# A change to a kernel

A Trainium2 kernel in Tile. Each change is traced through the code before it is run; then its result is given, and at the end why.

## The inputs

From the reference program:

~~~python
kernel_name = 'mk_conv_preact_d2_conv_nchw96_69f851'
~~~

The reference program's inputs, by name, type and shape:

~~~text
x: float32 [32, 96, 56, 56]
L0_conv_w1: float32 [576, 96, 1, 1]
L0_conv_b1: float32 [576]
L0_conv_g1: float32 [576]
L0_conv_be1: float32 [576]
L0_conv_m1: float32 [576]
L0_conv_v1: float32 [576]
L0_conv_w2: float32 [576, 1, 3, 3]
L0_conv_b2: float32 [576]
L0_conv_g2: float32 [576]
L0_conv_be2: float32 [576]
L0_conv_m2: float32 [576]
L0_conv_v2: float32 [576]
L0_conv_w3: float32 [96, 576, 1, 1]
L0_conv_b3: float32 [96]
L0_conv_g3: float32 [96]
L0_conv_be3: float32 [96]
L0_conv_m3: float32 [96]
L0_conv_v3: float32 [96]
L1_conv_conv0_w: float32 [32, 32, 3, 3]
L1_conv_conv0_b: float32 [32]
L1_conv_conv05_w: float32 [64, 64, 1, 1]
L1_conv_conv05_b: float32 [64]
L1_conv_conv1_w: float32 [64, 64, 1, 1]
L1_conv_conv1_b: float32 [64]
L1_conv_conv2_w: float32 [96, 96, 3, 3]
L1_conv_conv2_b: float32 [96]
L1_conv_alpha_w1: float32 [8, 32]
L1_conv_alpha_b1: float32 [8]
L1_conv_alpha_w2: float32 [1, 8]
L1_conv_alpha_b2: float32 [1]
L1_conv_gfreq_w1: float32 [8, 32]
L1_conv_gfreq_b1: float32 [8]
L1_conv_gfreq_w2: float32 [128, 8]
L1_conv_gfreq_b2: float32 [128]
L1_conv_gsp_w1: float32 [8, 32]
L1_conv_gsp_b1: float32 [8]
L1_conv_gsp_w2: float32 [64, 8]
L1_conv_gsp_b2: float32 [64]
L1_conv_gfft_w1: float32 [8, 32]
L1_conv_gfft_b1: float32 [8]
L1_conv_gfft_w2: float32 [128, 8]
L1_conv_gfft_b2: float32 [128]
~~~

## The kernel

This version passes the check below. Parts that the changes do not touch are left out, as marked.

~~~python
import math
from contextlib import ExitStack
import concourse.bass as bass
import concourse.tile as tile
from concourse import bass_isa, mybir
from concourse._compat import with_exitstack
from concourse.masks import make_identity
F32 = mybir.dt.float32
F32R = mybir.dt.float32r
BF16 = mybir.dt.bfloat16
FP8 = mybir.dt.float8e4
U8 = mybir.dt.uint8
U32 = mybir.dt.uint32
AF = mybir.ActivationFunctionType
ALU = mybir.AluOpType
AX = mybir.AxisListType
PSUM = bass.MemoryType.PSUM
C, H, W = 96, 56, 56
HW = H * W
HID = 576
NB = 5
NQ = HID // 32
HH, HN = H // 2, 14 * W // 2
PQ = 30
QS = (HH + 1) * PQ + 2
NCH = 7
CR = H // NCH
CN = CR * W
G = 32
L = 57
MAGIC = 1.5 * 2.0**23
TWO_PI = 6.283185
BN_EPS = 1e-5
SLACK = 0.3
GO_F, GO_T, GO_S, NGO = 0, 64, 128, 160
GI_FR, GI_FI, GI_S, GI_TR, GI_TI = 160, 288, 416, 544, 672
NG = 800
def blk(b):
    return 128 if b < NB - 1 else HID - 128 * (NB - 1)
def view(ap, offset, dims):
    return bass.AP(ap.tensor, ap.offset + offset, [list(ap.ap[0])] + [list(d) for d in dims])
class Step:
    def __init__(self, run, key=None, after=(), psum=None, until=None, **work):
        self.run, self.key, self.after, self.work = run, key, dict(after), work
        self.psum, self.until = psum, until
def arrange(streams, loose, buffers, lead, B):
    free = {"pe": 0.0}
    done = {}
# ... lines 49 to 53 left out
    def ready(x):
        return max([done[k] + lag for k, lag in x.after.items()], default=0.0)
    def stages(x):
        t = ready(x)
        if x.psum:
            t = max(t, held[x.psum][0])
        for eng, w in x.work.items():
            t = max(t, free.get(eng, 0.0))
            yield eng, t, t + w
            t += w
    def settle(x):
        lacking = [k for k in x.after if k not in done]
        if lacking:
            asleep.setdefault(lacking[0], []).append(x)
        else:
            awake.append(x)
    def issue(x):
        end = ready(x)
        for eng, t, end in list(stages(x)):
            free[eng] = end
            if x.psum and eng == x.until:
                held[x.psum] = held[x.psum][1:] + [end]
        x.run()
        if x.key is not None:
            done[x.key] = end
            for y in asleep.pop(x.key, []):
                settle(y)
# ... lines 81 to 95 left out
        _, _, n = min(options)
# ... lines 97 to 101 left out
def block_kernel(ctx: ExitStack, tc: tile.TileContext, out: bass.AP, a: dict):
    nc = tc.nc
    x_in = a["x"]
    B = x_in.shape[0]
    cp = ctx.enter_context(tc.tile_pool(name="const", bufs=1))
    xp = ctx.enter_context(tc.tile_pool(name="xp", bufs=3))
    p2 = ctx.enter_context(tc.tile_pool(name="p2", bufs=2))
    ps0 = ctx.enter_context(tc.tile_pool(name="ps0", bufs=2, space=PSUM))
    ps1 = ctx.enter_context(tc.tile_pool(name="ps1", bufs=4, space=PSUM))
    dp = ctx.enter_context(tc.tile_pool(name="dram", bufs=2, space=bass.MemoryType.DRAM))
    def bank(pool, name):
        return pool.tile([128, 512], F32, tag="bank", name=name)
    def pair(name):
        return ps0.tile([128, 2, 512], F32, tag="pair", name=name)
    xts = {}
    def load(i):
        xt = xp.tile([C, HW], F32, tag="x", name=f"x{i}")
        src = x_in[i].rearrange("c h w -> c (h w)")
        for at in range(0, HW, 2 * HN):
            nc.sync.dma_start(out=xt[:, at : at + 2 * HN], in_=src[:, at : at + 2 * HN])
        xts[i] = xt
    load(0)
    def const(name, eng=nc.scalar):
        src = a[name]
        t = cp.tile(list(src.shape), F32, tag=name, name=name)
        eng.dma_start(out=t, in_=src)
        return t
    gmat = const("gmat")
    with tc.tile_pool(name="prep", bufs=1) as pp:
        def load_tmp(name):
            src = a[name]
            t = pp.tile(list(src.shape), F32, tag=name, name=name)
            nc.scalar.dma_start(out=t, in_=src)
            return t
        def quantise(w, p, name, dst=None):
            nc.scalar.activation(w, w, AF.Tanh)
            mx = pp.tile([p, 1], F32, tag=f"mx{name}", name=f"mx{name}")
            nc.vector.tensor_reduce(mx, w, AX.X, ALU.max, apply_absolute_value=True)
            am = pp.tile([p, 1], F32, tag=f"am{name}", name=f"am{name}")
            nc.gpsimd.partition_all_reduce(am, mx, p, bass_isa.ReduceOp.max)
            rc = pp.tile([p, 1], F32, tag=f"rc{name}", name=f"rc{name}")
            nc.vector.tensor_scalar(am, am, 2.0, None, ALU.mult)
            nc.vector.reciprocal(rc, am)
            nc.vector.tensor_scalar(w, w, rc, 0.5, ALU.mult, ALU.add)
            nc.vector.tensor_scalar(w, w, 15.0, MAGIC, ALU.mult, ALU.add)
            nc.vector.tensor_scalar(w, w, MAGIC, 2.0, ALU.subtract, ALU.mult)
            nc.vector.tensor_scalar(w, w, 15.0, None, ALU.subtract)
            if dst is not None:
                nc.vector.tensor_copy(dst, w, saturate=False)
        w1 = cp.tile([C, 128 * NB], F32R, tag="w1r", name="w1r")
        nc.vector.memset(w1[:, HID:].bitcast(F32), 0.0)
        quantise(load_tmp("w1"), C, "1", w1[:, :HID])
        w2 = load_tmp("w2")
        quantise(w2, 128, "2")
        nc.vector.tensor_tensor(w2, w2, load_tmp("mask2"), ALU.mult)
        w3 = cp.tile([128, NB * C], FP8, tag="w3q", name="w3q")
        quantise(load_tmp("w3"), 128, "3", w3)
        eye = load_tmp("eye16")
        dw = []
        for g in range(NQ):
            d = cp.tile([128, 4, 64], FP8, tag=f"dw{g}", name=f"dw{g}")
            nc.vector.tensor_tensor(
                view(d.rearrange("p s m -> p (s m)"), 0, [[64, 4], [4, 16], [1, 4]]),
                view(w2, 16 * g, [[4, 4], [0, 16], [1, 4]]),
                view(eye, 0, [[0, 4], [1, 16], [0, 4]]),
                ALU.mult,
                saturate=False,
            )
            dw.append(d)
        v5 = load_tmp("vec576")
        v4 = load_tmp("vec32")
        v3 = load_tmp("vec96")
        def batchnorm(v, p, at, n, name):
            col = lambda k: v[:, at + k * n : at + (k + 1) * n]
            s = cp.tile([p, n], F32, tag=f"s{name}", name=f"s{name}")
            o = cp.tile([p, n], F32, tag=f"o{name}", name=f"o{name}")
            nc.vector.tensor_scalar(s, col(4), BN_EPS, None, ALU.add)
            nc.scalar.activation(s, s, AF.Sqrt)
            nc.vector.reciprocal(s, s)
            nc.vector.tensor_tensor(s, s, col(1), ALU.mult)
            nc.vector.tensor_tensor(o, col(0), col(3), ALU.subtract)
            nc.vector.tensor_tensor(o, o, s, ALU.mult)
            nc.vector.tensor_tensor(o, o, col(2), ALU.add)
            return s, o
        A1, B1 = batchnorm(v5, 128, 0, NB, "1")
        nc.vector.tensor_scalar(A1, A1, 16.0, None, ALU.mult)
        nc.vector.tensor_scalar(B1, B1, 16.0 * 15.0, 7.5, ALU.mult, ALU.add)
        A2, B2 = batchnorm(v4, 128, 0, NQ, "2")
# ... lines 190 to 193 left out
        def signed(name, factor):
            w = const(name)
            f = load_tmp(factor)
            nc.vector.tensor_tensor(w, w, f, ALU.mult)
            return w
        raw = load_tmp("wc")
        wc = cp.tile([C, 6, 3 * C], F32, tag="wcw", name="wcw")
        tap = lambda k: raw[:, 3 * C * k : 3 * C * (k + 1)]
        sm = pp.tile([C, 3 * C], F32, tag="wsum", name="wsum")
        nc.vector.tensor_scalar(wc[:, 0, :], tap(0), 1.0 / 4, None, ALU.mult)
        nc.gpsimd.tensor_copy(wc[:, 5, :], tap(2))
        nc.vector.tensor_tensor(sm, tap(0), tap(2), ALU.add)
        for k, op in ((1, ALU.add), (2, ALU.subtract)):
            nc.vector.tensor_tensor(wc[:, k, :], sm, tap(1), op)
            nc.vector.tensor_scalar(wc[:, k, :], wc[:, k, :], -1.0 / 6, None, ALU.mult)
# ... lines 209 to 213 left out
        bias1 = signed("bias1", "bcoef1")
        cw2 = signed("cw2", "coef2")
    p1 = ctx.enter_context(tc.tile_pool(name="p1", bufs=1))
    p3 = ctx.enter_context(tc.tile_pool(name="p3", bufs=3))
    ident32 = const("ident32")
    e2t, e2 = const("e2t"), const("e2")
    ee = const("ee")
# ... lines 221 to 227 left out
    mhalf = cp.tile([C, 1], F32, tag="mhalf", name="mhalf")
    nc.vector.memset(mhalf, -0.5)
    hids = []
    for k in range(2):
        t = cp.tile([128, 128], F32, tag=f"hid{k}", name=f"hid{k}")
        nc.gpsimd.memset(t, 0.0)
        nc.gpsimd.memset(t[G : G + 1], 1.0)
        hids.append(t)
    q1s = []
    for k in range(2):
        t = cp.tile([128, 4, QS], FP8, tag=f"q1s{k}", name=f"q1s{k}")
# ... lines 239 to 241 left out
    for b in range(NB):
        t = cp.tile([128, 4, 2 * HN], FP8, tag=f"q2_{b}", name=f"q2_{b}")
# ... lines 244 to 246 left out
    s0 = cp.tile([128, QS], F32, tag="s0", name="s0")
    nc.gpsimd.memset(s0, 0.0)
    cat = cp.tile([C, H + 2, W + 2], F32, tag="cat", name="cat")
    nc.gpsimd.memset(cat, 0.0)
    def group_stats(s, stats, name):
        def first():
            mv = p2.tile([C, 2], F32, tag="mv", name=f"mv{name}")
            st = p2.tile([C, 4], F32, tag="st", name=f"st{name}")
            mean, rstd, gap, d = (st[:, k : k + 1] for k in range(4))
            s["mean"], s["rstd"], s["gap"], s["dev"] = mean, rstd, gap, d
            nc.vector.bn_aggr(mv, stats().rearrange("p c s -> p (c s)"))
            pm = bank(ps1, f"pm{name}")
            nc.tensor.matmul(pm[:C, 0:1], gmat, mv[:, 0:1], start=True, stop=True)
            nc.vector.tensor_copy(mean, pm[:C, 0:1])
            nc.vector.tensor_tensor(d, mv[:, 0:1], mean, ALU.subtract)
            s["t"] = p2.tile([C, 1], F32, tag="gt", name=f"gt{name}")
            nc.vector.scalar_tensor_tensor(s["t"], d, d, mv[:, 1:2], ALU.mult, ALU.add)
        def second():
            pv = bank(ps1, f"pv{name}")
            nc.tensor.matmul(pv[:C, 0:1], gmat, s["t"], start=True, stop=True)
            ve = p2.tile([C, 1], F32, tag="ve", name=f"ve{name}")
            nc.vector.tensor_scalar(ve, pv[:C, 0:1], 1e-5, None, ALU.add)
            nc.gpsimd.tensor_tensor(s["rstd"], ve, mhalf, ALU.pow)
            nc.vector.tensor_tensor(s["gap"], s["dev"], s["rstd"], ALU.mult)
        return first, second
    def quant_act(ps, scale, offset, dst, whole):
        nc.scalar.activation(dst, ps, AF.Relu, bias=offset, scale=scale)
        w = whole.bitcast(U32)
        nc.vector.tensor_scalar(w, w, 4, 0x0F0F0F0F, ALU.logical_shift_right, ALU.bitwise_and)
    stats2 = {}
    loose = []
    def layer0(i):
        s = {"d": {}}
        def parity(u, half=None):
            if half is None:
                return view(xts[i], W * (u // 2) + u % 2, [[2 * W, HH], [2, HH]])
            return view(xts[i], W * (u // 2) + u % 2 + 2 * W * 14 * half, [[2 * W, 14], [2, HH]])
        first, second = group_stats(s, lambda: s["bn"], f"a{i}")
        def count(j):
            if j == 0:
                s["bn"] = p2.tile([C, NCH, 6], F32, tag="bn", name=f"bn{i}")
            nc.vector.bn_stats(s["bn"][:, j, :], xts[i][:, j * CN : (j + 1) * CN])
        def norm():
            mean, rstd = s["mean"], s["rstd"]
            stats2[i] = p2.tile([C, 8, 6], F32, tag="bn2", name=f"bn2{i}")
            ab = p2.tile([C, 2], F32, tag="ab", name=f"ab{i}")
            nc.vector.tensor_scalar(ab[:, 0:1], rstd, 1.0, None, ALU.add)
            nc.vector.tensor_scalar(ab[:, 1:2], mean, rstd, None, ALU.mult)
            nc.vector.tensor_tensor(ab[:, 1:2], B3, ab[:, 1:2], ALU.subtract)
            s["ab"] = ab
            s["hi"] = p1.tile([C, 4, 2 * HN], F32R, tag="hi", name=f"hi{i}")
            s["lo"] = p1.tile([C, 4, 2 * HN], F32R, tag="lo", name=f"lo{i}")
        def split(u):
            v = p1.tile([C, 2 * HN], F32, tag="v", name=f"v{i}_{u}")
            nc.vector.tensor_scalar(
                v.rearrange("p (h w) -> p h w", w=HH), parity(u), s["mean"], s["rstd"], ALU.subtract, ALU.mult
            )
            nc.scalar.copy(s["hi"][:, u, :], v)
            nc.gpsimd.tensor_tensor(s["lo"][:, u, :], v, s["hi"][:, u, :].bitcast(F32), ALU.subtract)
            if u == 3:
                nc.gpsimd.tensor_scalar(xts[i], xts[i], s["ab"][:, 0:1], s["ab"][:, 1:2], ALU.mult, ALU.add)
        def expand(b, u):
            k = blk(b)
            ps = pair(f"pe{i}_{b}_{u}")
            for half in range(2):
                for n, part in enumerate((s["hi"], s["lo"])):
                    nc.tensor.matmul(
                        ps[:, half, :HN],
                        w1[:, 128 * b : 128 * (b + 1)],
                        part[:, u, HN * half : HN * (half + 1)],
                        start=(n == 0),
                        stop=(n == 1),
                    )
            q = q1s[(NB * i + b) % 2]
            q = q[:k, u, :]
            dst = view(q.bitcast(U8), PQ * (u // 2) + u % 2, [[14 * PQ, 2], [PQ, 14], [1, HH]])
            src = ps[:k, :, :HN].rearrange("p a (h w) -> p a h w", w=HH)
            quant_act(src, A1[:k, b : b + 1], B1[:k, b : b + 1], dst, q)
        def leave(b, u):
            n = blk(b) // 32
            if u == 0:
                s["sd", b] = dp.tile([4, 16, 2 * n, QS], FP8, tag=f"sd{n}", name=f"sd{i}_{b}")
            q = q1s[(NB * i + b) % 2]
            nc.sync.dma_start(out=s["sd", b][u], in_=q[: blk(b), u, :])
        def enter(b, h):
            d = p3.tile([128, 4, QS], FP8, tag="d", name=f"d{i}_{b}_{h}")
            n = 4 * QS - 4
            src = s["sd", b][:, :, 4 * h : 4 * (h + 1), :].rearrange("u c g n -> (u c) (g n)")[:, :n]
            src = bass.AP(src.tensor, src.offset, [list(src.ap[0]), [1, 2], [1, n]])
            nc.sync.dma_start(out=d.rearrange("p g n -> p (g n)")[:, :n], in_=src)
            for g in range(2):
                s["d"][b, 2 * h + g] = d[:, 2 * g : 2 * g + 2, :]
        def depthwise(b, g):
            n = 4 * b + g
            ps = pair(f"pd{i}_{n}")
            for half in range(2):
                for y in range(2):
                    for t in range(2):
                        nc.tensor.matmul(
                            ps[64 * t : 64 * (t + 1), half, :HN],
                            dw[n][:, 2 * t + y, :],
                            view(s["d"][b, g][:, t, :], PQ * (14 * half + y), [[PQ, 14], [1, HH]]),
                            start=(y == 0),
                            stop=(y == 1),
                        )
            q = p3.tile([128, 2 * HN], FP8, tag="q2s", name=f"q2s{i}_{n}")
            quant_act(ps[:, :, :HN], A2[:, n : n + 1], B2[:, n : n + 1], q.bitcast(U8).rearrange("p (a n) -> p a n", n=HN), q)
            s["q", b, g] = q
        def leave2(b, g):
            n = blk(b) // 32
            if g == 0:
                s["gd", b] = dp.tile([n, 32, 4, 2 * HN], FP8, tag=f"gd{n}", name=f"gd{i}_{b}")
            nc.sync.dma_start(out=s["gd", b][g], in_=s["q", b, g])
        def enter2(b):
            nc.sync.dma_start(out=q2[b][: blk(b)], in_=s["gd", b].rearrange("g c u n -> (g c) u n"))
        def project(u):
            ps = pair(f"pp{i}_{u}")
            for half in range(2):
                for b in range(NB):
                    nc.tensor.matmul(
                        ps[:C, half, :HN],
                        w3[:, b * C : (b + 1) * C],
                        q2[b][:, u, HN * half : HN * (half + 1)],
                        start=(b == 0),
                        stop=(b == NB - 1),
                    )
            for half in range(2):
                part = parity(u, half)
                src = ps[:C, half, :HN].rearrange("p (h w) -> p h w", w=HH)
                nc.vector.scalar_tensor_tensor(part, src, A3, part, ALU.mult, ALU.add)
        def stats(j):
            nc.vector.bn_stats(stats2[i][:, j, :], xts[i][:, j * 392 : (j + 1) * 392])
        groups_of = lambda b: range(blk(b) // 32)
        K = lambda *k: (i,) + k
# ... lines 381 to 396 left out
        deep = [
            [
# ... lines 399 to 407 left out
                )
                for g in groups_of(b)
            ]
            for b in range(NB)
        ]
        tail = [
            Step(lambda u=u: project(u), after={K("in2", NB - 1): 2.6}, psum="pair", until="dve", pe=1.75, dve=1.25) for u in range(4)
        ]
        tail += [Step(lambda j=j: stats(j), K("stats", j), dve=0.55) for j in range(8)]
        q = list(body[0])
        for b in range(1, NB):
            q += body[b] + deep[b - 1]
        for b in range(NB):
            loose.extend([Step(lambda b=b, u=u: leave(b, u), K("out", b, u), {K("e", b, u): 0.0}, sp=0.6) for u in range(4)])
            for h in range(blk(b) // 64):
                loose.append(Step(lambda b=b, h=h: enter(b, h), K("in", b, h), {K("out", b, 3): 2.3}, sp=0.6))
            for g in groups_of(b):
                loose.append(Step(lambda b=b, g=g: leave2(b, g), K("out2", b, g), {K("w", b, g): 0.0}, sp=0.6))
            last = K("out2", b, blk(b) // 32 - 1)
            loose.append(Step(lambda b=b: enter2(b), K("in2", b), {last: 2.3}, sp=0.6))
        return head, q + deep[NB - 1] + tail
    def layer1(i):
        s = {}
        first, second = group_stats(s, lambda: stats2[i], f"b{i}")
        def norm():
            mean, rstd = s["mean"], s["rstd"]
            s["F"] = p1.tile([G * 3 + 2, HW], F32, tag="F", name=f"F{i}")
            nc.vector.tensor_scalar(
                s["F"][2 * G : 3 * G], xts[i][G : 2 * G], mean[G : 2 * G], rstd[G : 2 * G], ALU.subtract, ALU.mult
            )
        def leave_x(g):
            if g == 0:
                s["xd"] = dp.tile([G, HW], F32, tag="xd", name=f"xd{i}")
            nc.sync.dma_start(out=s["xd"][16 * g : 16 * (g + 1)], in_=s["F"][2 * G + 16 * g : 2 * G + 16 * (g + 1)])
        def enter_x(g):
            if g == 0:
                s["xh"] = p1.tile([2 * H, G // 2, W], F32, tag="h", name=f"xh{i}")
            for q in range(2):
                c = 16 * g + 8 * q
                src = s["xd"][c : c + 8].rearrange("c (h w) -> h c w", w=W)
                nc.sync.dma_start(out=s["xh"][H * q : H * (q + 1), 8 * g : 8 * (g + 1), :], in_=src)
        def norm1():
            mean, rstd = s["mean"], s["rstd"]
            s["T"] = p1.tile([128, HW], F32, tag="torus", name=f"torus{i}")
            nc.vector.tensor_scalar(s["T"][:G], xts[i][2 * G :], mean[2 * G :], rstd[2 * G :], ALU.subtract, ALU.mult)
        def norm0(u):
            mean, rstd = s["mean"], s["rstd"]
            nc.vector.tensor_scalar(
                view(s0[32 * u : 32 * u + 32], PQ * (u // 2) + u % 2, [[PQ, HH], [1, HH]]),
                view(xts[i][:G], W * (u // 2) + u % 2, [[2 * W, HH], [2, HH]]),
                mean[:G],
                rstd[:G],
                ALU.subtract,
                ALU.mult,
            )
        def hidden():
            ph = bank(ps1, f"ph{i}")
            nc.tensor.matmul(ph[:G, 0:1], mw1, s["gap"], start=True, stop=True)
            hid = hids[i % 2]
            nc.scalar.activation(hid[:G], view(ph[:G], 0, [[0, 128]]), AF.Relu, bias=mb1, scale=1.0)
            s["hid"] = hid
        def gate_row():
            hid = s["hid"]
            pg = bank(ps1, f"pg{i}")
            nc.tensor.matmul(pg[:, :NGO], hid, mw2[:, :NGO], start=True, stop=True)
            s["outer"] = p2.tile([128, NGO], F32, tag="outer", name=f"outer{i}")
            nc.scalar.activation(s["outer"], pg[:, :NGO], AF.Copy, scale=hid[:, 0:1])
            pa = bank(ps1, f"pa{i}")
            nc.tensor.matmul(pa[: 2 * L, 0:1], mwa, hid[:, 0:1], start=True, stop=True)
            s["al"] = p2.tile([2 * L, 1], F32, tag="al", name=f"al{i}")
            nc.scalar.activation(s["al"], pa[: 2 * L, 0:1], AF.Sigmoid, bias=mba, scale=1.0)
        def gates():
# ... lines 480 to 486 left out
            sg = p1.tile([128, 288], F32, tag="sg", name=f"sg{i}")
            nc.scalar.activation(sg, po[:, 0:288], AF.Sigmoid)
            tmp = p1.tile([128, 256], F32, tag="gtmp", name=f"gtmp{i}")
# ... lines 490 to 496 left out
            g1 = p2.tile([128, 64], F32, tag="g1", name=f"g1{i}")
            nc.vector.tensor_reduce(g1, view(tmp, 0, [[4, 64], [1, 4]]), AX.X, ALU.add)
            nc.vector.tensor_tensor(g1, g1, bias1, ALU.add)
            tm2 = p1.tile([128, 128], F32, tag="gtmp", name=f"gtm2{i}")
# ... lines 501 to 506 left out
            g2 = p2.tile([128, 32], F32, tag="g2", name=f"g2{i}")
            nc.vector.tensor_reduce(g2, view(tm2, 0, [[4, 32], [1, 4]]), AX.X, ALU.add)
            g0 = p1.tile([128, 512], F32, tag="g0", name=f"g0{i}")
# ... lines 510 to 514 left out
            tab = p2.tile([2 * L, 4, L], F32, tag="tab", name=f"tab{i}")
            rnd = p1.tile([2 * L, 4 * L], F32, tag="gtmp", name=f"rnd{i}")
# ... lines 517 to 524 left out
        def forward_h(g):
            if g == 0:
                s["u"] = p1.tile([2 * W, 16, L], F32, tag="u", name=f"u{i}")
            ps = bank(ps1, f"pf{i}_{g}")
            for k in range(4):
                c = 2 * (4 * g + k)
                lhs = s["xh"][:, c : c + 2, :].rearrange("p c w -> p (c w)")
                nc.tensor.matmul(ps[: 2 * W, 2 * L * k : 2 * L * (k + 1)], lhs, e2t, start=True, stop=True)
            dst = s["u"][:, 8 * g : 8 * g + 8, :].rearrange("p k l -> p (k l)")
            nc.scalar.copy(dst, ps[: 2 * W, : 8 * L])
        def forward_w(g):
            if g == 0:
                s["cs"] = p1.tile([2 * L, 17, 2, L], F32, tag="cs", name=f"cs{i}")
# ... lines 538 to 541 left out
            U = ps[: 2 * L, : 8 * L].rearrange("p (k l) -> p k l", l=L)
# ... lines 543 to 547 left out
        def inverse_w(g):
            if g == 0:
                s["v"] = p1.tile([2 * L, 17, 2 * W], F32, tag="u", name=f"v{i}")
            n = 4 if g < 4 else 1
            ps = bank(ps1, f"pi{i}_{g}")
            for k in range(n):
                lhs = s["cs"][:, 4 * g + k].rearrange("p q l -> p (q l)")
                nc.tensor.matmul(ps[: 2 * L, 2 * W * k : 2 * W * (k + 1)], lhs, e2, start=True, stop=True)
            dst = s["v"][:, 4 * g : 4 * g + n, :].rearrange("p k w -> p (k w)")
            nc.scalar.copy(dst, ps[: 2 * L, : 2 * W * n])
        def inverse_h(g):
            if g == 0:
                s["pq"] = p1.tile([2 * H, G + 1, W], F32, tag="h", name=f"pq{i}")
# ... lines 561 to 571 left out
        def leave_pq(g):
            n = 16 if g < 2 else 1
            s["pd", g] = dp.tile([2 * H, n, W], F32, tag=f"pd{g}", name=f"pd{i}_{g}")
            nc.sync.dma_start(out=s["pd", g], in_=s["pq"][:, 16 * g : 16 * g + n, :])
        def enter_pq(g):
            n = 16 if g < 2 else 1
            for q in range(2):
                at = G * q + 16 * g if g < 2 else 3 * G + q
                nc.sync.dma_start(
                    out=s["F"][at : at + n].rearrange("c (h w) -> c h w", w=W),
                    in_=s["pd", g][H * q : H * (q + 1)].rearrange("h c w -> c h w"),
                )
        def rows(j):
            return slice(1 + CR * j, 1 + CR * (j + 1))
        def mix_f(h):
            sq = p1.tile([128, 2, HN], F32, tag="Z", name=f"sq{i}_{h}")
# ... lines 588 to 604 left out
        def transpose(g):
            if g == 0:
                s["xt"] = p1.tile([2 * W, H // 2, G], F32, tag="xt", name=f"xt{i}")
            ps = bank(ps1, f"pt{i}_{g}")
            for k in range(14):
                at = (28 * g + 2 * k) * W
                nc.tensor.transpose(ps[: 2 * W, G * k : G * (k + 1)], s["T"][:G, at : at + 2 * W], ident32)
            dst = s["xt"][:, 14 * g : 14 * g + 14, :].rearrange("p k c -> p (k c)")
            nc.vector.tensor_copy(dst, ps[: 2 * W, : 14 * G])
# ... lines 614 to 628 left out
        def reverse(q):
            src, dst = s["T"][: 2 * G], s["T"][2 * G :]
            if q == 0:
                nc.gpsimd.tensor_copy(dst[:, 0:1], src[:, 0:1])
                nc.gpsimd.tensor_copy(dst[:, 1:W], view(src, W - 1, [[-1, W - 1]]))
                nc.gpsimd.tensor_copy(view(dst, W, [[W, H - 1]]), view(src, HW - W, [[-W, H - 1]]))
            h = max(14 * q, 1)
            n = 14 * q + 14 - h
            nc.scalar.copy(
                view(dst, W * h + 1, [[W, n], [1, W - 1]]), view(src, W * (H - h) + W - 1, [[-W, n], [-1, W - 1]])
            )
# ... lines 640 to 656 left out
        def spatial(half):
            ps = bank(ps1, f"ps{i}_{half}")
            for t in range(4):
                nc.tensor.matmul(
                    ps[:, :HN],
                    s["g0"][:, 128 * t : 128 * (t + 1)],
                    view(s0, PQ * (14 * half + t // 2) + t % 2, [[PQ, 14], [1, HH]]),
                    start=(t == 0),
                    stop=(t == 3),
                )
            for u in range(4):
                dst = view(
                    cat.rearrange("p h w -> p (h w)")[2 * G : C],
                    (W + 2) * (1 + 28 * half + u // 2) + 1 + u % 2,
                    [[2 * (W + 2), 14], [2, HH]],
                )
                src = ps[32 * u : 32 * u + 32, :HN].rearrange("p (h w) -> p h w", w=HH)
                nc.scalar.activation(dst, src, AF.Identity, bias=b0[2 * G : C], scale=1.0)
        catf = cat.rearrange("p h w -> p (h w)")
        def winograd(half, part):
            if part == 0:
                s["V", half] = p1.tile([C, 6, 7 * (W + 2)], F32, tag=("torus", "F")[half], name=f"V{i}_{half}")
                s["T"] = p1.tile([C, 4, 7 * (W + 2)], F32, tag="cs", name=f"T{i}_{half}")
            V, T = s["V", half], s["T"]
            pitch = W + 2
            d = lambda j: view(catf, pitch * (28 * half + j), [[4 * pitch, 7], [1, pitch]])
            rows3 = lambda t: t.rearrange("p (q w) -> p q w", w=pitch)
            t = lambda k: T[:, k, :]
            v = lambda k: V[:, k, :]
            def stt(o, a, f, b):
                nc.vector.scalar_tensor_tensor(o, a, f, b, ALU.mult, ALU.add)
            def tt(o, a, b, op=ALU.subtract):
                nc.vector.tensor_tensor(o, a, b, op)
            if part == 0:
                stt(rows3(t(0)), d(2), -4.0, d(4))
                stt(rows3(t(1)), d(1), -4.0, d(3))
                tt(v(1), t(0), t(1), ALU.add)
                tt(v(2), t(0), t(1))
            elif part == 1:
                tt(rows3(t(2)), d(4), d(2))
                tt(rows3(t(3)), d(3), d(1))
                stt(v(3), t(3), 2.0, t(2))
                stt(v(4), t(3), -2.0, t(2))
            else:
                tt(rows3(t(0)), d(0), d(2))
                stt(v(0), t(0), 4.0, t(2))
                tt(rows3(t(1)), d(5), d(3))
                stt(v(5), t(3), -4.0, t(1))
        def final(half, k):
            V = s["V", half][:, k, :].rearrange("p (q w) -> p q w", w=W + 2)
            ps = bank(ps1, f"pc{i}_{half}_{k}")
            for dx in range(3):
                nc.tensor.matmul(
                    ps[:C, :HN],
                    wc[:, k, C * dx : C * (dx + 1)],
                    V[:, :, dx : dx + W],
                    start=(dx == 0),
                    stop=(dx == 2),
                )
            m = ps[:C, :HN]
            if k in (1, 3):
                if k == 1:
                    s["mc"] = p1.tile([C, 2, HN], F32, tag="xt", name=f"mc{i}_{half}")
                c = s["mc"][:, k // 2, :]
                if k == 1:
                    nc.scalar.activation(c, m, AF.Identity, bias=bc, scale=1.0)
                else:
                    nc.scalar.copy(c, m)
                s["m"] = c
                return
            def row(j):
                return view(xts[i], W * (28 * half + j), [[4 * W, 7], [1, W]])
            t3 = lambda t: t.rearrange("p (q w) -> p q w", w=W)
            def add(j, t):
                nc.vector.tensor_tensor(row(j), row(j), t3(t), ALU.add)
            if k in (2, 4):
                if k == 2:
                    s["md"] = p1.tile([C, 4, HN], F32, tag="cs", name=f"md{i}_{half}")
                ad = s["md"][:, k - 2 : k, :]
                nc.vector.tensor_tensor(ad[:, 0, :], s["m"], m, ALU.add)
                nc.vector.tensor_tensor(ad[:, 1, :], s["m"], m, ALU.subtract)
            if k == 4:
                a, b, c, e = (s["md"][:, q, :] for q in range(4))
                y = p1.tile([C, 2, HN], F32, tag="Z", name=f"my{i}_{half}")
                for j, (f, u, v) in ((1, (2.0, e, b)), (2, (4.0, c, a))):
                    nc.vector.scalar_tensor_tensor(y[:, j - 1, :], u, f, v, ALU.mult, ALU.add)
                    add(j, y[:, j - 1, :])
                nc.vector.tensor_tensor(a, a, c, ALU.add)
                nc.vector.scalar_tensor_tensor(b, e, 8.0, b, ALU.mult, ALU.add)
                add(0, a)
                add(3, b)
            if k in (0, 5):
                j = 0 if k == 0 else 3
                nc.vector.tensor_tensor(row(j), row(j), t3(m), ALU.add)
        def store(half):
            dst = out[i].rearrange("c h w -> c (h w)")
            for at in range(4 * HN * half, 4 * HN * (half + 1), 2 * HN):
                nc.sync.dma_start(out=dst[:, at : at + 2 * HN], in_=xts[i][:, at : at + 2 * HN])
        def each(w, f, n):
            return [(w, lambda k=k: f(k)) for k in range(n)]
        K = lambda *k: (i, 1) + k
        S = Step
        q = [
            S(first, K("first"), {(i, "stats", 7): 0.3}, pe=0.2, dve=1.2),
            S(second, K("second"), {K("first"): 0.3}, pe=0.2, dve=0.4),
            S(norm, K("norm"), {K("second"): 1.2, (i - 1, 1, "c", 1, 5): 0.0} if i else {K("second"): 1.2}, dve=1.9),
            S(norm1, K("norm1"), dve=1.9),
            S(hidden, K("hidden"), {K("second"): 1.2}, pe=0.3, act=0.3),
        ]
        q += [S(lambda u=u: norm0(u), K("norm0"), dve=0.7) for u in range(4)]
# ... lines 767 to 822 left out
def _eigenvectors(n):
# ... lines 824 to 828 left out
    S = s[idx] + np.diag(np.fft.fft(s).real)
    r = n // 2
    P = np.zeros((n, n))
# ... lines 832 to 839 left out
    CS = P @ S @ P.T
# ... lines 841 to 847 left out
    E = np.zeros((n, n + 1))
# ... lines 849 to 851 left out
def _constants():
# ... lines 853 to 859 left out
    E = np.fft.fftshift(_eigenvectors(H), axes=1)
    e57 = np.zeros((L, W), f)
    e57[:55], e57[56] = E[:55], E[55]
    k["e2"], k["e2t"] = np.kron(np.eye(2), e57).astype(f), np.kron(np.eye(2), e57.T).astype(f)
    col = e57.astype(np.float64).sum(1)
    k["ee"] = np.tile(np.outer(col, col), (2, 1)).astype(f)
    n = np.arange(W)
    ker = np.zeros(W)
    ker[1::2] = 2.0 / W / np.tan(np.pi * n[1::2] / W)
    hil = ker[(n[:, None] - n[None, :]) % W]
    k["hil2"] = np.kron(np.eye(2), hil.T).astype(f)
    pat = np.zeros((128, W))
    pat[0, 0] = 1.0
    kk = np.arange(1, W // 2)
    pat[1] = -(2.0 / W) * np.sin(2 * np.pi * kk[:, None] * n / W).sum(0)
    k["pat"] = pat.astype(f)
    l = np.arange(L)
    sums = np.tile(l[:, None] + l[None, :], (2, 1))
    k["freq"] = np.concatenate([0.5 * sums, 0.5 * sums, 0.25 * sums, 0.25 * sums], axis=1).astype(f)
    k["turn"] = np.tile(np.array([0.25, 0.0, 0.25, 0.0]), (2 * L, 1)).astype(f)
    k["eye16"] = np.tile(np.repeat(np.eye(16, dtype=f), 2, axis=0), (4, 1))
    k["mask2"] = _taps(np.ones((HID, 3, 3), f))
    rr, ir, ri, ii = np.eye(4) / 2
    coef1 = np.zeros((4, 32, 2, 32, 4))
    for row, (re, im) in ((0, (rr - ii, ri + ir)), (1, (-ri - ir, rr - ii)), (2, (rr + ii, ir - ri))):
        coef1[row, :, 0], coef1[row, :, 1] = re, im
    k["coef1"] = coef1.reshape(128, 256).astype(f)
    bco = np.zeros((128, 2, 32))
    bco[96] = 1.0 / W
    bco[97, 0], bco[97, 1] = -1.0 / W, 1.0 / W
    k["bcoef1"] = bco.reshape(128, 64).astype(f)
    coef2 = np.zeros((4, 32, 32, 4))
    for rep, c in enumerate((rr + ii, ri - ir, rr - ii, ri + ir)):
        coef2[rep] = c
    k["coef2"] = coef2.reshape(128, 128).astype(f)
    return perm, k
def _groups():
    import numpy as np
    rows = []
    for b in range(NB):
        n = blk(b) // 32
        rows += [128 * b + 2 * n * np.arange(16)[None, :] + 2 * g + np.arange(2)[:, None] for g in range(n)]
    return np.stack(rows).reshape(NQ, 32)
def _rows():
    return _groups().reshape(-1)
def _taps(w):
    import numpy as np
    t = np.zeros((4, 16, 2, NQ, 2, 2, 4), np.float32)
    w = w[_groups()].reshape(NQ, 2, 16, 3, 3).transpose(2, 0, 1, 3, 4)
    for u in range(4):
        for sh in range(4):
            for o in range(4):
                dy = 2 * (sh // 2) - u // 2 - o // 2
                dx = 2 * (sh % 2) - u % 2 - o % 2
                if abs(dy) <= 1 and abs(dx) <= 1:
                    t[u, :, sh % 2, :, :, sh // 2, o] = w[:, :, :, dy + 1, dx + 1]
    return t.reshape(128, NQ * 16)
def _dense_taps(w):
    import numpy as np
    t = np.zeros((4, G, 4, 4, G), np.float32)
    for u in range(4):
        for sh in range(4):
            for o in range(4):
                dy = 2 * (sh // 2) - u // 2 - o // 2
                dx = 2 * (sh % 2) - u % 2 - o % 2
                if abs(dy) <= 1 and abs(dx) <= 1:
                    t[u, :, sh, o] = w[:, :, dy + 1, dx + 1].T
    return t.reshape(128, 512)
def _layout(inputs):
    import numpy as np
    f = np.float32
    perm, k = _constants()
    g0 = lambda n: np.asarray(inputs["L0_conv_" + n])
    g1 = lambda n: np.asarray(inputs["L1_conv_" + n])
    def hidden(v):
        p = np.zeros((NB * 128,) + v.shape[1:], f)
        p[:HID] = v
        return np.moveaxis(p.reshape((NB, 128) + v.shape[1:]), 0, 1)
    k["x"] = np.asarray(inputs["x"])
    k["w1"] = g0("w1")[:, :, 0, 0].T
    k["w2"] = _taps(g0("w2")[:, 0])
    k["w3"] = hidden(g0("w3")[:, _rows(), 0, 0].T).reshape(128, NB * C)
    names = ("b", "g", "be", "m", "v")
    k["vec576"] = np.stack([hidden(g0(n + "1")) for n in names], axis=1).reshape(128, 5 * NB)
    by32 = lambda v: np.repeat(v[_groups()].T, 4, axis=0)
    k["vec32"] = np.stack([by32(g0(n + "2")) for n in names], axis=1).reshape(128, 5 * NQ)
    k["vec96"] = np.stack([g0(n) for n in ("b3", "g3", "be3", "m3", "v3")], axis=1)
    def by_parts(w):
        return w[:, :, 0, 0].reshape(2, G, 2, G).transpose(3, 1, 2, 0).reshape(G, G, 4)
    cw1 = np.zeros((4, 32, 2, 32, 4), f)
    cw1[:] = by_parts(g1("conv05_w"))[None, :, None]
    k["cw1"] = cw1.reshape(128, 256)
    b = g1("conv05_b").reshape(2, G)
    bias1 = np.zeros((128, 2, 32), f)
    bias1[96], bias1[97] = b, b[::-1]
    k["bias1"] = bias1.reshape(128, 64)
    k["cw2"] = np.tile(by_parts(g1("conv1_w"))[None], (4, 1, 1, 1)).reshape(128, 128)
    k["bias2"] = np.zeros((128, G), f)
    k["bias2"][:2] = g1("conv1_b").reshape(2, G)
    mlps = ("alpha", "gfreq", "gsp", "gfft")
    start = {"alpha": G, "gfreq": G, "gsp": 0, "gfft": 2 * G}
# ... lines 961 to 972 left out
    for name, lo, hi, to in at:
# ... lines 974 to 980 left out
    k["mba"] = np.tile(g1("alpha_b2")[None], (2 * L, 1))
    k["w0p"] = _dense_taps(g1("conv0_w"))
    k["b0"] = np.tile(g1("conv0_b"), 3)[:, None]
# ... lines 984 to 986 left out
def kernel(**inputs):
# ... lines 988 to 992 left out
    for name, v in _layout(inputs).items():
        v = np.ascontiguousarray(v)
        arrays[f"in_{name}_dram"] = v
        args[name] = nc.dram_tensor(f"in_{name}_dram", v.shape, mybir.dt.from_np(v.dtype), kind="ExternalInput").ap()
    out = nc.dram_tensor("out_0_dram", arrays["in_x_dram"].shape, F32, kind="ExternalOutput").ap()
# ... lines 998 to 1002 left out
~~~

## The check

Each version is built for the chip and then run in the instruction-level simulator with its race detector on. The run must end, and the outputs must be finite and agree with the reference within bounds. A version can fail by a data race, a semaphore race, a deadlock, NaN or inf, wrong values, a read of memory that it has not written, or a refusal by the build. The simulator fills memory that was never written with NaN and refuses most reads of bytes that still belong to an earlier tile. Tile gives a tile its slot at its first write; tiles of one tag take their slots in the order in which the code first writes them, while other ready work may be reordered; a deadlock over slots is found when the kernel is built.

## Change 1, to the kernel above

~~~diff
--- before.py
+++ after.py
@@ -156,14 +156,14 @@
         nc.vector.tensor_tensor(w2, w2, load_tmp("mask2"), ALU.mult)
         w3 = cp.tile([128, NB * C], FP8, tag="w3q", name="w3q")
         quantise(load_tmp("w3"), 128, "3", w3)
-        eye = load_tmp("eye16")
+        eye = load_tmp("eye8")
         dw = []
         for g in range(NQ):
-            d = cp.tile([128, 4, 64], FP8, tag=f"dw{g}", name=f"dw{g}")
+            d = cp.tile([128, 4, 32], FP8, tag=f"dw{g}", name=f"dw{g}")
             nc.vector.tensor_tensor(
-                view(d.rearrange("p s m -> p (s m)"), 0, [[64, 4], [4, 16], [1, 4]]),
-                view(w2, 16 * g, [[4, 4], [0, 16], [1, 4]]),
-                view(eye, 0, [[0, 4], [1, 16], [0, 4]]),
+                view(d.rearrange("p s m -> p (s m)"), 0, [[32, 4], [4, 8], [1, 4]]),
+                view(w2, 16 * g, [[4, 4], [0, 8], [1, 4]]),
+                view(eye, 0, [[0, 4], [1, 8], [0, 4]]),
                 ALU.mult,
                 saturate=False,
             )
@@ -214,7 +214,8 @@
         bias1 = signed("bias1", "bcoef1")
         cw2 = signed("cw2", "coef2")
     p1 = ctx.enter_context(tc.tile_pool(name="p1", bufs=1))
-    p3 = ctx.enter_context(tc.tile_pool(name="p3", bufs=3))
+    p4 = ctx.enter_context(tc.tile_pool(name="p4", bufs=2))
+    p3 = ctx.enter_context(tc.tile_pool(name="p3", bufs=2))
     ident32 = const("ident32")
     e2t, e2 = const("e2t"), const("e2")
     ee = const("ee")
@@ -269,9 +270,10 @@
             nc.gpsimd.tensor_tensor(s["rstd"], ve, mhalf, ALU.pow)
             nc.vector.tensor_tensor(s["gap"], s["dev"], s["rstd"], ALU.mult)
         return first, second
-    def quant_act(ps, scale, offset, dst, whole):
+    def levels(ps, scale, offset, dst):
         nc.scalar.activation(dst, ps, AF.Relu, bias=offset, scale=scale)
-        w = whole.bitcast(U32)
+    def integers(q):
+        w = q.bitcast(U32)
         nc.vector.tensor_scalar(w, w, 4, 0x0F0F0F0F, ALU.logical_shift_right, ALU.bitwise_and)
     stats2 = {}
     loose = []
@@ -318,45 +320,55 @@
                         stop=(n == 1),
                     )
             q = q1s[(NB * i + b) % 2]
-            q = q[:k, u, :]
-            dst = view(q.bitcast(U8), PQ * (u // 2) + u % 2, [[14 * PQ, 2], [PQ, 14], [1, HH]])
+            dst = view(q[:k, u, :].bitcast(U8), PQ * (u // 2) + u % 2, [[14 * PQ, 2], [PQ, 14], [1, HH]])
             src = ps[:k, :, :HN].rearrange("p a (h w) -> p a h w", w=HH)
-            quant_act(src, A1[:k, b : b + 1], B1[:k, b : b + 1], dst, q)
-        def leave(b, u):
+            levels(src, A1[:k, b : b + 1], B1[:k, b : b + 1], dst)
+            if u % 2:
+                integers(q[:k, u - 1 : u + 1, :].rearrange("p u n -> p (u n)"))
+        def leave(b, r):
             n = blk(b) // 32
-            if u == 0:
-                s["sd", b] = dp.tile([4, 16, 2 * n, QS], FP8, tag=f"sd{n}", name=f"sd{i}_{b}")
+            if r == 0:
+                s["sd", b] = dp.tile([4, 8, 4 * n, QS], FP8, tag=f"sd{n}", name=f"sd{i}_{b}")
             q = q1s[(NB * i + b) % 2]
-            nc.sync.dma_start(out=s["sd", b][u], in_=q[: blk(b), u, :])
+            dst = s["sd", b][2 * r : 2 * r + 2].rearrange("u c g n -> (c g) u n")
+            nc.sync.dma_start(out=dst, in_=q[: blk(b), 2 * r : 2 * r + 2, :])
         def enter(b, h):
-            d = p3.tile([128, 4, QS], FP8, tag="d", name=f"d{i}_{b}_{h}")
-            n = 4 * QS - 4
-            src = s["sd", b][:, :, 4 * h : 4 * (h + 1), :].rearrange("u c g n -> (u c) (g n)")[:, :n]
-            src = bass.AP(src.tensor, src.offset, [list(src.ap[0]), [1, 2], [1, n]])
-            nc.sync.dma_start(out=d.rearrange("p g n -> p (g n)")[:, :n], in_=src)
+            d = p4.tile([128, 8, QS], FP8, tag="d", name=f"d{i}_{b}_{h}")
+            n = 8 * QS - 32
+            src = s["sd", b][:, :, 8 * h : 8 * (h + 1), :].rearrange("u c g n -> (u c) (g n)")[:, :n]
+            flat = d.rearrange("p g n -> p (g n)")[:, :n]
+            (pitch, _), row = flat.ap
+            for y in range(2):
+                part = bass.AP(src.tensor, src.offset + PQ * y, [list(src.ap[0]), [1, 2], [1, n]])
+                dst = bass.AP(flat.tensor, flat.offset + pitch * y, [[2 * pitch, 64], list(row)])
+                nc.sync.dma_start(out=dst, in_=part)
             for g in range(2):
-                s["d"][b, 2 * h + g] = d[:, 2 * g : 2 * g + 2, :]
+                s["d"][b, 2 * h + g] = d[:, 4 * g : 4 * g + 4, :]
         def depthwise(b, g):
             n = 4 * b + g
             ps = pair(f"pd{i}_{n}")
             for half in range(2):
-                for y in range(2):
-                    for t in range(2):
-                        nc.tensor.matmul(
-                            ps[64 * t : 64 * (t + 1), half, :HN],
-                            dw[n][:, 2 * t + y, :],
-                            view(s["d"][b, g][:, t, :], PQ * (14 * half + y), [[PQ, 14], [1, HH]]),
-                            start=(y == 0),
-                            stop=(y == 1),
-                        )
-            q = p3.tile([128, 2 * HN], FP8, tag="q2s", name=f"q2s{i}_{n}")
-            quant_act(ps[:, :, :HN], A2[:, n : n + 1], B2[:, n : n + 1], q.bitcast(U8).rearrange("p (a n) -> p a n", n=HN), q)
-            s["q", b, g] = q
-        def leave2(b, g):
+                for t in range(4):
+                    nc.tensor.matmul(
+                        ps[32 * t : 32 * (t + 1), half, :HN],
+                        dw[n][:, t, :],
+                        view(s["d"][b, g][:, t, :], PQ * 14 * half, [[PQ, 14], [1, HH]]),
+                        start=True,
+                        stop=True,
+                    )
+            if g % 2 == 0:
+                s["q", b, g // 2] = p3.tile([128, 2, 2 * HN], FP8, tag="q2s", name=f"q2s{i}_{n}")
+            q = s["q", b, g // 2]
+            dst = q[:, g % 2, :].bitcast(U8).rearrange("p (a n) -> p a n", n=HN)
+            levels(ps[:, :, :HN], A2[:, n : n + 1], B2[:, n : n + 1], dst)
+            if g % 2:
+                integers(q.rearrange("p g n -> p (g n)"))
+        def leave2(b, h):
             n = blk(b) // 32
-            if g == 0:
+            if h == 0:
                 s["gd", b] = dp.tile([n, 32, 4, 2 * HN], FP8, tag=f"gd{n}", name=f"gd{i}_{b}")
-            nc.sync.dma_start(out=s["gd", b][g], in_=s["q", b, g])
+            dst = s["gd", b][2 * h : 2 * h + 2].rearrange("g c u n -> (c u) g n")
+            nc.sync.dma_start(out=dst, in_=s["q", b, h])
         def enter2(b):
             nc.sync.dma_start(out=q2[b][: blk(b)], in_=s["gd", b].rearrange("g c u n -> (g c) u n"))
         def project(u):
@@ -418,12 +430,12 @@
         for b in range(1, NB):
             q += body[b] + deep[b - 1]
         for b in range(NB):
-            loose.extend([Step(lambda b=b, u=u: leave(b, u), K("out", b, u), {K("e", b, u): 0.0}, sp=0.6) for u in range(4)])
+            loose.extend([Step(lambda b=b, r=r: leave(b, r), K("out", b, r), {K("e", b, 2 * r + 1): 0.0}, sp=0.6) for r in range(2)])
             for h in range(blk(b) // 64):
-                loose.append(Step(lambda b=b, h=h: enter(b, h), K("in", b, h), {K("out", b, 3): 2.3}, sp=0.6))
-            for g in groups_of(b):
-                loose.append(Step(lambda b=b, g=g: leave2(b, g), K("out2", b, g), {K("w", b, g): 0.0}, sp=0.6))
-            last = K("out2", b, blk(b) // 32 - 1)
+                loose.append(Step(lambda b=b, h=h: enter(b, h), K("in", b, h), {K("out", b, 1): 2.3}, sp=1.1))
+            for h in range(blk(b) // 64):
+                loose.append(Step(lambda b=b, h=h: leave2(b, h), K("out2", b, h), {K("w", b, 2 * h + 1): 0.0}, sp=0.6))
+            last = K("out2", b, blk(b) // 64 - 1)
             loose.append(Step(lambda b=b: enter2(b), K("in2", b), {last: 2.3}, sp=0.6))
         return head, q + deep[NB - 1] + tail
     def layer1(i):
@@ -674,34 +686,30 @@
                 nc.scalar.activation(dst, src, AF.Identity, bias=b0[2 * G : C], scale=1.0)
         catf = cat.rearrange("p h w -> p (h w)")
         def winograd(half, part):
+            pitch = W + 2
+            n = 7 * pitch
             if part == 0:
-                s["V", half] = p1.tile([C, 6, 7 * (W + 2)], F32, tag=("torus", "F")[half], name=f"V{i}_{half}")
-                s["T"] = p1.tile([C, 4, 7 * (W + 2)], F32, tag="cs", name=f"T{i}_{half}")
-            V, T = s["V", half], s["T"]
-            pitch = W + 2
-            d = lambda j: view(catf, pitch * (28 * half + j), [[4 * pitch, 7], [1, pitch]])
-            rows3 = lambda t: t.rearrange("p (q w) -> p q w", w=pitch)
-            t = lambda k: T[:, k, :]
-            v = lambda k: V[:, k, :]
+                s["V", half] = p1.tile([C, 6, n], F32, tag=("torus", "F")[half], name=f"V{i}_{half}")
+                s["T"] = p1.tile([C, 4, n], F32, tag="cs", name=f"T{i}_{half}")
+                s["U"] = p1.tile([C, 7, 2 * pitch], F32, tag="Z", name=f"U{i}_{half}")
+            V, T, U = s["V", half], s["T"], s["U"]
+            d = lambda j, m: view(catf, pitch * (28 * half + j), [[4 * pitch, 7], [1, m * pitch]])
+            d4 = lambda j: view(catf, pitch * (28 * half + j), [[4 * pitch, 7], [pitch, 4], [1, pitch]])
             def stt(o, a, f, b):
                 nc.vector.scalar_tensor_tensor(o, a, f, b, ALU.mult, ALU.add)
-            def tt(o, a, b, op=ALU.subtract):
-                nc.vector.tensor_tensor(o, a, b, op)
             if part == 0:
-                stt(rows3(t(0)), d(2), -4.0, d(4))
-                stt(rows3(t(1)), d(1), -4.0, d(3))
-                tt(v(1), t(0), t(1), ALU.add)
-                tt(v(2), t(0), t(1))
+                stt(U, d(1, 2), -4.0, d(3, 2))
+                for k, op in ((1, ALU.add), (2, ALU.subtract)):
+                    v = V[:, k, :].rearrange("p (q w) -> p q w", w=pitch)
+                    nc.vector.tensor_tensor(v, U[:, :, pitch:], U[:, :, :pitch], op)
             elif part == 1:
-                tt(rows3(t(2)), d(4), d(2))
-                tt(rows3(t(3)), d(3), d(1))
-                stt(v(3), t(3), 2.0, t(2))
-                stt(v(4), t(3), -2.0, t(2))
+                by_row = view(T.rearrange("p k n -> p (k n)"), 0, [[pitch, 7], [n, 4], [1, pitch]])
+                nc.vector.tensor_tensor(by_row, d4(2), d4(0), ALU.subtract)
+                stt(V[:, 3, :], T[:, 1, :], 2.0, T[:, 2, :])
+                stt(V[:, 4, :], T[:, 1, :], -2.0, T[:, 2, :])
             else:
-                tt(rows3(t(0)), d(0), d(2))
-                stt(v(0), t(0), 4.0, t(2))
-                tt(rows3(t(1)), d(5), d(3))
-                stt(v(5), t(3), -4.0, t(1))
+                ends = view(V.rearrange("p k n -> p (k n)"), 0, [[5 * n, 2], [1, n]])
+                stt(ends, T[:, 0:2, :], -4.0, T[:, 2:4, :])
         def final(half, k):
             V = s["V", half][:, k, :].rearrange("p (q w) -> p q w", w=W + 2)
             ps = bank(ps1, f"pc{i}_{half}_{k}")
@@ -724,30 +732,27 @@
                     nc.scalar.copy(c, m)
                 s["m"] = c
                 return
-            def row(j):
-                return view(xts[i], W * (28 * half + j), [[4 * W, 7], [1, W]])
-            t3 = lambda t: t.rearrange("p (q w) -> p q w", w=W)
-            def add(j, t):
-                nc.vector.tensor_tensor(row(j), row(j), t3(t), ALU.add)
+            def rows(j, m=1):
+                return view(xts[i], W * (28 * half + j), [[4 * W, 7], [2 * W, m], [1, W]])
+            def twice(t):
+                return view(t, 0, [[W, 7], [0, 2], [1, W]])
+            once = lambda t: t.rearrange("p (q w) -> p q w", w=W)
             if k in (2, 4):
                 if k == 2:
                     s["md"] = p1.tile([C, 4, HN], F32, tag="cs", name=f"md{i}_{half}")
                 ad = s["md"][:, k - 2 : k, :]
                 nc.vector.tensor_tensor(ad[:, 0, :], s["m"], m, ALU.add)
                 nc.vector.tensor_tensor(ad[:, 1, :], s["m"], m, ALU.subtract)
-            if k == 4:
-                a, b, c, e = (s["md"][:, q, :] for q in range(4))
-                y = p1.tile([C, 2, HN], F32, tag="Z", name=f"my{i}_{half}")
-                for j, (f, u, v) in ((1, (2.0, e, b)), (2, (4.0, c, a))):
-                    nc.vector.scalar_tensor_tensor(y[:, j - 1, :], u, f, v, ALU.mult, ALU.add)
-                    add(j, y[:, j - 1, :])
-                nc.vector.tensor_tensor(a, a, c, ALU.add)
-                nc.vector.scalar_tensor_tensor(b, e, 8.0, b, ALU.mult, ALU.add)
-                add(0, a)
-                add(3, b)
+                if k == 2:
+                    for q in range(2):
+                        nc.vector.tensor_tensor(rows(q, 2), rows(q, 2), twice(ad[:, q, :]), ALU.add)
+                else:
+                    nc.vector.tensor_tensor(rows(0), rows(0), once(ad[:, 0, :]), ALU.add)
+                    for r, f in ((1, 2.0), (2, 4.0), (3, 8.0)):
+                        nc.vector.scalar_tensor_tensor(rows(r), once(ad[:, r % 2, :]), f, rows(r), ALU.mult, ALU.add)
             if k in (0, 5):
                 j = 0 if k == 0 else 3
-                nc.vector.tensor_tensor(row(j), row(j), t3(m), ALU.add)
+                nc.vector.tensor_tensor(rows(j), rows(j), once(m), ALU.add)
         def store(half):
             dst = out[i].rearrange("c h w -> c (h w)")
             for at in range(4 * HN * half, 4 * HN * (half + 1), 2 * HN):
@@ -877,7 +882,7 @@
     sums = np.tile(l[:, None] + l[None, :], (2, 1))
     k["freq"] = np.concatenate([0.5 * sums, 0.5 * sums, 0.25 * sums, 0.25 * sums], axis=1).astype(f)
     k["turn"] = np.tile(np.array([0.25, 0.0, 0.25, 0.0]), (2 * L, 1)).astype(f)
-    k["eye16"] = np.tile(np.repeat(np.eye(16, dtype=f), 2, axis=0), (4, 1))
+    k["eye8"] = np.tile(np.repeat(np.eye(8, dtype=f), 4, axis=0), (4, 1))
     k["mask2"] = _taps(np.ones((HID, 3, 3), f))
     rr, ir, ri, ii = np.eye(4) / 2
     coef1 = np.zeros((4, 32, 2, 32, 4))
@@ -898,21 +903,19 @@
     rows = []
     for b in range(NB):
         n = blk(b) // 32
-        rows += [128 * b + 2 * n * np.arange(16)[None, :] + 2 * g + np.arange(2)[:, None] for g in range(n)]
+        rows += [128 * b + 4 * n * np.arange(8)[None, :] + 4 * g + np.arange(4)[:, None] for g in range(n)]
     return np.stack(rows).reshape(NQ, 32)
-def _rows():
-    return _groups().reshape(-1)
 def _taps(w):
     import numpy as np
-    t = np.zeros((4, 16, 2, NQ, 2, 2, 4), np.float32)
-    w = w[_groups()].reshape(NQ, 2, 16, 3, 3).transpose(2, 0, 1, 3, 4)
+    t = np.zeros((4, 8, 4, NQ, 4, 4), np.float32)
+    w = w[_groups()].reshape(NQ, 4, 8, 3, 3).transpose(2, 0, 1, 3, 4)
     for u in range(4):
         for sh in range(4):
             for o in range(4):
                 dy = 2 * (sh // 2) - u // 2 - o // 2
                 dx = 2 * (sh % 2) - u % 2 - o % 2
                 if abs(dy) <= 1 and abs(dx) <= 1:
-                    t[u, :, sh % 2, :, :, sh // 2, o] = w[:, :, :, dy + 1, dx + 1]
+                    t[u, :, 2 * (sh % 2) + sh // 2, :, :, o] = w[:, :, :, dy + 1, dx + 1]
     return t.reshape(128, NQ * 16)
 def _dense_taps(w):
     import numpy as np
@@ -938,7 +941,7 @@
     k["x"] = np.asarray(inputs["x"])
     k["w1"] = g0("w1")[:, :, 0, 0].T
     k["w2"] = _taps(g0("w2")[:, 0])
-    k["w3"] = hidden(g0("w3")[:, _rows(), 0, 0].T).reshape(128, NB * C)
+    k["w3"] = hidden(g0("w3")[:, _groups().reshape(-1), 0, 0].T).reshape(128, NB * C)
     names = ("b", "g", "be", "m", "v")
     k["vec576"] = np.stack([hidden(g0(n + "1")) for n in names], axis=1).reshape(128, 5 * NB)
     by32 = lambda v: np.repeat(v[_groups()].T, 4, axis=0)
~~~

### Trace

1. Hunks in order, without judgement.
- `eye16` becomes `eye8`, and each `dw{g}` goes from [128,4,64] to [128,4,32] with a new product view.
- A pool `p4` (bufs=2) is added, and `p3` drops from 3 bufs to 2.
- `quant_act` is split into `levels` (ScalarE) and `integers` (VectorE).
- `expand` runs `integers` over two parities at odd u. `leave` moves two parities per DMA, and `sd` is [4,8,4n,QS].
- `enter` fills d [128,8,QS] with two DMAs on alternate partitions.
- `depthwise` uses four M=32 matmuls per half. `q2s` is [128,2,784], and `leave2` moves two groups.
- The loose steps are re-keyed.
- `winograd` gains U (tag "Z"), and T (tag "cs") is first written in part 1.
- `final` accumulates straight into `xts` and drops y.
- `eye8`, `_groups`, `_taps` and the w3 order change on the host.

2. Product view. The column of w2 is 16g+4t+o, from `view(w2, 16 * g, [[4, 4], [0, 8], [1, 4]])`. `_taps` ends as (128, NQ*16) with trailing axes (NQ, 4 t, 4 o), so it agrees. The partition is u*32+c*4+s, and `np.repeat(np.eye(8), 4, axis=0)` tiled 4 times gives one-hot c there. So dw[p, t, 4c+o] is the tap for channel (t,c).

3. `expand`. For u=0 only `levels` runs; for u=1 `integers` takes q[:k,0:2,:], which is 1744 bytes or 436 words. For u=2,3 the offset is 1744, a multiple of 4. Would a byte be shifted twice? Every data byte is rewritten by `levels` before its one shift. Padding keeps 0 under the shift if it starts at 0, but its initialisation is in left-out lines that the diff does not touch. `leave(b, r)` follows `K("e", b, 2 * r + 1)`, the step that runs `integers`.

4. `leave`. With n=4, blk=128: "(c g)" is 8*16=128 rows of pitch QS, matching q[:128]. With n=2 it is 8*8=64. Channel = 4n*c + g. `_groups` has 4n*c + 4g + t, so group g holds t=0..3; this agrees with d[:, 4g:4g+4].

5. `enter`, in numbers: QS = 29*30+2 = 872 and n = 6976-32 = 6944. The largest source index is 30+1+6943 = 6974, inside 6976. The source has 32 rows × 2 shifts and the destination 64 partitions, at 2*(2*uc+sx)+y = 4uc+2sx+y. `_taps` puts the tap at `2 * (sh % 2) + sh // 2`, which is 2sx+sy. They agree.

The last slot starts at 7*872 = 6104 and has 840 written bytes. The matmul's last read is 420+390+27 = 837, so it is covered. Partition y=0 takes even rows and y=1 odd rows; all 128 are written before the matmul through tracked dependencies.

Is the partition step of two legal? It sits in dim 0, and the Trainium skill's DMA page says the DGE takes the partition from dim 0 only; it sets no unit-step rule for DMA.

6. `depthwise`. Outputs start at 0, 32, 64, 96, legal column positions by the Trainium skill's TensorE page. Each matmul has start and stop true in its own quadrant. The Trainium skill's PSUM page makes clearing go by bank × quadrant, so no group loses bits. K=128 now holds all four shifts, so no accumulation over y is needed. Output partition is 32t+4c+o = 4(8t+c)+o. `by32` repeats `_groups` rows four times, with index 8t+c: same order. `"g c u n -> (c u) g n"` uses 4c+u, and w3 follows `_groups().reshape(-1)`. Closed.

7. q2s life. g=0 makes the tile and g=1 finishes it; `integers` covers 1568 bytes. `leave2(b, 0)` waits for "w",b,1. For blk=64 there is one h, and `last` is "out2",b,0. With two slots, tile h+2 waits on the DMA of tile h, which needs only earlier depthwise steps. No cycle.

8. d life. Two slots of 6976 bytes. enter(b+1,0) waits for depthwise on d(b,0), and that depends on nothing later. No cycle there either. "out" keys now end at 1; the printed user of key 3 was changed too. Whether body or deep lines name key 3 is left out.

9. Space. d grows 10464 to 13952, q2s 2352 to 3136, dw falls by 18*128 = 2304, and "Z" rises from 3136 to 3248. Net growth is about 2.1 KiB, less any other p3 tag losing a buffer. The total cannot be formed because tiles are left out. This stays a modest risk.

10. `winograd` algebra. U = [d3-4d1, d4-4d2]; V1 is the sum and V2 is second minus first, as before. T[k] = d(k+2)-d(k). V3 = 2T1+T2, V4 = -2T1+T2, V0 = -4T0+T2 = 4(d0-d2)+(d4-d2), V5 = -4T1+T3. All equal the old values. The last row read is 28+24+5 = 57, inside 58.

11. Slot order of "cs". T is now first written in part 1, while md is first written at k=2. Could md take the only slot first? If final(half,2) preceded winograd(half,1) in code, md would be held until k=4, which needs V4 and so T: a cycle. The step order is in left-out lines, so this cannot be settled. U on "Z" is used inside part 0 alone and replaces y, so it adds no held slot across parts.

12. `final`. With a=m1+m2, b=m1-m2: k=2 adds a to rows 0,2 and b to rows 1,3. k=4 adds c to row 0, 2e to 1, 4c to 2, 8e to 3, where `ad[:, r % 2, :]` gives e for odd r and c for 2. m0 and m5 reach rows 0 and 3. bc enters once through m1. Only one operand is PSUM in each instruction.

13. Shapes in `final`. rows(j) with m=1 is [C,7,1,W], while `once` gives [C,7,W]. Element counts are equal, 392, and the order is the same, so the values match. Whether the builder objects to the unit dim is not shown. The inner `rows` is local to `final`, so `rows(j)` elsewhere keeps its meaning.

14. Weighing. No certain fault was found. Open points include the unit dim, the "cs" order and the space total, all on unprinted behaviour or lines. The riskiest new access is the half-partition DMA into d, closed by `[[2 * pitch, 64], list(row)]` matching the index in `_taps`. The forecast is a pass, with a build refusal or slot deadlock as the likeliest miss.

Verdict before the run: it passes the check (chance of passing: 66 in 100).

### Result

The version passed the check.

## Why change 1 passed

A near version read memory that it had not written, or went out of bounds:

~~~text
RuntimeError: Attempt to read data for sbuf tensor q2s0_2_481 (id: 113) accessed memory that's partially uninitialized
~~~

From that version to this one:

~~~diff
--- before.py
+++ after.py
@@ -358,6 +358,6 @@
                     )
             if g % 2 == 0:
-                s["q", b] = p3.tile([128, 2, 2 * HN], FP8, tag="q2s", name=f"q2s{i}_{n}")
-            q = s["q", b]
+                s["q", b, g // 2] = p3.tile([128, 2, 2 * HN], FP8, tag="q2s", name=f"q2s{i}_{n}")
+            q = s["q", b, g // 2]
             dst = q[:, g % 2, :].bitcast(U8).rearrange("p (a n) -> p a n", n=HN)
             levels(ps[:, :, :HN], A2[:, n : n + 1], B2[:, n : n + 1], dst)
@@ -369,5 +369,5 @@
                 s["gd", b] = dp.tile([n, 32, 4, 2 * HN], FP8, tag=f"gd{n}", name=f"gd{i}_{b}")
             dst = s["gd", b][2 * h : 2 * h + 2].rearrange("g c u n -> (c u) g n")
-            nc.sync.dma_start(out=dst, in_=s["q", b])
+            nc.sync.dma_start(out=dst, in_=s["q", b, h])
         def enter2(b):
             nc.sync.dma_start(out=q2[b][: blk(b)], in_=s["gd", b].rearrange("g c u n -> (g c) u n"))
~~~

The easiest place to break is the q2s handle. `leave2` is a loose step: its lambda looks up the tile when it is issued, and `{K("w", b, 2 * h + 1): 0.0}` sets only the earliest moment. For a block of 128 channels, `depthwise(b, 2)` makes a second tile. `s["q", b, g // 2]`, read back as `s["q", b, h]`, keeps the two handles apart however late the DMA is issued.

The near version used `s["q", b]` in both functions. Its message names `q2s0_2`, which by `name=f"q2s{i}_{n}"` is image 0, n=2, so b=0, g=2: the second tile of block 0. Likely `leave2(0, 0)` was issued after `depthwise(0, 2)` and before `depthwise(0, 3)`; it then fetched that tile while only its `g % 2 == 0` half was written. `integers` runs only at odd g, after both halves, so it is not the likely reader.

The rule comes from the code and the message: Tile orders accesses to the tile it is given, and a Python dictionary key decides which tile that is. On the values, `2 * (sh % 2) + sh // 2` in `_taps` agrees with the partition order that `enter` builds.

On a chip. No chip run of this version is shown, and a pass in the simulator leaves that open.

The trace in hindsight. The outcome rests on steps 2 to 6, 10 and 12, whose layout and algebra hold on recount. Step 7 checks slots and the wait for `"w",b,1`, but not the key: it does not test a `leave2(b, 0)` issued after `depthwise(b, 2)`, which broke the near version.

Step 9 is false in "about 2.1 KiB": with each slot padded to 32 bytes, 3488 + 736 - 2304 + 128 = 2048 bytes, 2.00 KiB.

The pass settles, for the checker, the unit dim of step 13, the "cs" order of step 11 and the space of step 9. Step 3's padding and step 8's remaining key users rested on left-out lines.

To carry over. When a change merges two results into one tile and hands it through a dictionary to a step that may be issued later, check that the key is distinct for every tile live before that step is issued, since a dependency on the producer gives only the earliest moment of the lookup.
